# A change to a kernel

A Trainium2 kernel in raw Bass. Each change is traced through the code before it is run; then its result is given, and at the end why.

## The inputs

The reference program's inputs, by name, type and shape:

~~~text
x: float32 [4096, 128]
adj: float32 [4096, 4096]
L0_gnn_W: float32 [128, 128]
L0_gnn_b: float32 [128]
L1_gnn_W_msg: float32 [128, 128]
L1_gnn_b_msg: float32 [128]
L1_gnn_W_ih: float32 [384, 128]
L1_gnn_W_hh: float32 [384, 128]
L1_gnn_b_ih: float32 [384]
L1_gnn_b_hh: float32 [384]
L2_gnn_W_in: float32 [128, 128]
L2_gnn_W_out: float32 [128, 128]
L3_gnn_t: float32 [1]
L3_gnn_alpha: float32 [1]
L3_gnn_W: float32 [128, 128]
L3_gnn_b: float32 [128]
~~~

## The kernel

This version passes the check below.

~~~python
import concourse.bass as bass
from concourse import mybir
from contextlib import ExitStack
N = 4096
F = 128
P = 128
GC = 1024
NG = N // GC
GB = GC // P
NB = N // P
JB = 2
VU = GC // (JB * P)
NU = NB // JB
BANK = 512
CH = GC // BANK
CB = BANK // P
RAW = 4
SPLIT = 3
EPS = 1e-5
L0, L1, L2, L2T, L3 = range(5)
LAYER = [0, 1, 2, 2, 3]
def visits():
    out = []
    for i in range(NG):
        out += [(i, j, [], "rows") for j in range(i, NG)]
        out += [(i, j, [L0], "rows") for j in range(i)]
    out += [(2, 2, [L0], "cols"), (3, 3, [L0], "cols"), (2, 3, [L0], "cols"),
            (1, 1, [L0], "cols"), (1, 3, [L0, L1], "cols"), (1, 2, [L0, L1], "cols"),
            (0, 3, [L0, L1], "cols"), (0, 2, [L0, L1], "cols"), (0, 1, [L0, L1], "cols"), (0, 0, [L0], "cols")]
    out += [(1, 1, [L1], ""), (0, 0, [L1], ""), (1, 0, [L1], "cols"),
            (2, 1, [L1], "cols"), (2, 3, [L1], ""), (2, 2, [L1], ""), (2, 0, [L1, L2], "cols"),
            (3, 2, [L1], "cols"), (3, 0, [L1, L2], "cols"), (3, 1, [L1, L2], "cols"), (3, 3, [L1], "")]
    out += [(3, 0, [L2T], ""), (3, 1, [L2T], ""), (3, 2, [L2T], ""), (3, 2, [L2], ""), (3, 3, [L2T], ""),
            (3, 3, [L2], "")]
    out += [(2, j, [L2T], "") for j in range(NG)] + [(2, 1, [L2], ""), (2, 2, [L2], ""), (2, 3, [L2, L3], "")]
    out += [(1, j, [L2T], "") for j in range(NG)] + [(1, 3, [L2, L3], ""), (1, 2, [L2, L3], ""),
                                                     (1, 0, [L2], ""), (1, 1, [L2], "")]
    out += [(0, j, [L2T], "") for j in range(NG)] + [(0, 3, [L2, L3], ""), (0, 2, [L2, L3], ""),
                                                     (0, 1, [L2, L3], ""), (0, 0, [L2], "")]
    out += [(3, 3, [L3], ""), (3, 2, [L3], ""), (3, 1, [L3], ""), (3, 0, [L3], "")]
    out += [(2, 0, [L3], ""), (2, 1, [L3], ""), (2, 2, [L3], ""), (1, 0, [L3], ""), (1, 1, [L3], ""), (0, 0, [L3], "")]
    return out
VISITS = visits()
for _p in (L0, L1, L2, L2T, L3):
    assert sorted((g, j) for g, j, ps, _ in VISITS if _p in ps) == [(g, j) for g in range(NG) for j in range(NG)]
assert sorted((g, j) for g, j, _, s in VISITS if s == "cols") == [(g, j) for g in range(NG) for j in range(NG)]
SWEEP = NG * NG
UNITS = len(VISITS) * VU
PASS_ENDS = (SWEEP, SWEEP + 10, SWEEP + 21, len(VISITS) - 10, len(VISITS))
class Run:
    def __init__(self, p, g, first):
        self.p, self.g, self.first, self.last = p, g, first, first
    @property
    def closed(self):
        return (self.last + 1) * VU
def runs():
    out, open_run = [], {}
    for v, (g, _, products, _) in enumerate(VISITS):
        stage = sum(v >= end for end in PASS_ENDS)
        for p in products:
            if (p, g, stage) not in open_run:
                open_run[p, g, stage] = Run(p, g, v)
                out.append(open_run[p, g, stage])
            open_run[p, g, stage].last = v
    for r in out:
        same = [s for s in out if (s.p, s.g) == (r.p, r.g)]
        r.final = r is same[-1]
        r.has_partial = r.final and len(same) > 1
    freed = [-1, -1]
    before = [None, None]
    for v in range(len(VISITS)):
        for r in [r for r in out if r.first == v]:
            r.bank = min((0, 1), key=lambda b: freed[b])
            assert freed[r.bank] < v
            r.before = before[r.bank]
            before[r.bank], freed[r.bank] = r, r.last
    return out
RUNS = runs()
TURN_AT, PROJECT_AT = 1, 1
MSG_AT, GATES_AT, MIX_AT = (1, 6), (3, 8), (7, 12)
TAKE_AT, HIGH_AT = 2, 5
ACT_MSG_AT, ACT_GATES_AT, ACT_NEW_AT, GRU_HIGH_AT = (4, 9), (7, 12), (8, 13), 15
OWN_AT, ADD_OWN_AT, RESIDUAL_AT, NORM_AT, LOW_AT = 1, 3, 4, 5, 6
DVE_NEW_AT, DVE_MIX_AT, DVE_GRU_AT, GRU_NORM_AT, GRU_LOW_AT = (7, 12), (8, 13), (10, 14), 15, 16
SPAN = {L0: 4, L1: 12, L2: 4, L2T: 4, L3: 4}
TAIL = 18
class Epilogue:
    def __init__(self, run, start):
        self.run, self.p, self.g, self.start = run, run.p, run.g, start
        run.epilogue = self
def epilogues():
    out, free = [], 0
    for r in sorted((r for r in RUNS if r.final), key=lambda r: (r.last, r.p)):
        out.append(Epilogue(r, max(r.closed, free)))
        free = out[-1].start + SPAN[r.p]
    return out
EPILOGUES = epilogues()
def before(e, products):
    return sum(x.p in products for x in EPILOGUES[:EPILOGUES.index(e)])
PROJ = (L0, L2, L2T, L3)
SELF = (L0, L1, L3)
NORM = (L0, L1, L2)
NORM_OF = {(0, g): g for g in range(NG)}
for _e in EPILOGUES:
    if _e.p in NORM:
        NORM_OF[LAYER[_e.p] + 1, _e.g] = NG + before(_e, NORM)
SPLIT_NO = {}
for _u in range(UNITS):
    if VISITS[_u // VU][2]:
        SPLIT_NO[_u] = len(SPLIT_NO)
def splits_before(unit):
    return sum(u < unit for u in SPLIT_NO)
def takes(on_vector):
    out = {}
    for r in sorted(RUNS, key=lambda r: (take_unit(r), r.last, not r.final, r.p)):
        if r.has_partial == on_vector:
            out[r] = len(out)
    return out
def take_unit(r):
    return (r.epilogue.start if r.final and r.p != L1 else r.closed) + TAKE_AT
ACT_TAKES, DVE_TAKES = takes(False), takes(True)
W0, WMSG, WIH, WHH, WIN, WOUT, W3 = 0, 1, 2, 5, 8, 9, 10
NPAR = 11
WEIGHT = {L0: W0, L2: WIN, L2T: WOUT, L3: W3}
BR0, BR3 = 0, 1
BMSG, BIH, BHH = 0, 1, 4
NCOL = 7
def build_gnn(nc, x_in, a_rows, a_cols, params, rows, alpha, out):
    F32, F32R = mybir.dt.float32, mybir.dt.float32r
    ACT = mybir.ActivationFunctionType
    ALU = mybir.AluOpType
    AX = mybir.AxisListType
    ctx = ExitStack()
    with ctx:
        def sb(name, shape, dt=F32):
            return ctx.enter_context(nc.sbuf_tensor(name, shape, dt))
        def sem(name):
            return ctx.enter_context(nc.semaphore(name))
        raw = sb("raw", [P, RAW, JB * GC])
        a_high = sb("a_high", [P, SPLIT, JB * GC], F32R)
        a_low = sb("a_low", [P, SPLIT, JB * GC], F32R)
        x = sb("x", [P, NB, F])
        h_high = [sb(f"h_high{i}", [P, NB, F], F32R) for i in range(2)]
        h_low = [sb(f"h_low{i}", [P, NB, F], F32R) for i in range(2)]
        partial = [sb(f"partial{i}", [P, GC]) for i in range(NG)]
        par = sb("par", [P, NPAR * P + NCOL])
        cols = par[:, NPAR * P:]
        brow = sb("brow", [P, 2, F])
        alpha_col = sb("alpha_col", [P, 1])
        ybuf = sb("ybuf", [P, 2 * GC])
        y = ybuf[:, 0:GC]
        hsT = ybuf[:, GC:2 * GC]
        work = sb("work", [P, 2 * GC])
        tn = work[:, 0:GC]
        upd = work[:, GC:2 * GC]
        rrow = work[0:1, GC:2 * GC]
        msgT, gate_r, gate_z, new_n = (work[:, i * BANK:(i + 1) * BANK] for i in range(4))
        ident = sb("ident", [P, P])
        ones = sb("ones", [P, P])
        ones_r = sb("ones_r", [P, P], F32R)
        rsum = sb("rsum", [P, NB])
        csum = sb("csum", [P, NB])
        cpart = sb("cpart", [P, NG, NB])
        scale = {p: sb(f"scale{p}", [P, NB]) for p in PROJ}
        flag = sb("flag", [P, 2, NB])
        gbias = sb("gbias", [P, 2])
        one_m_a = sb("one_m_a", [P, 1])
        stats = sb("stats", [P, GB, 6])
        mv = sb("mv", [P, GB, 2])
        veps = sb("veps", [P, GB])
        rstd = sb("rstd", [P, GB])
        rscale = sb("rscale", [P, GB])
        mhalf = sb("mhalf", [P, GB])
        dplus = sb("dplus", [P, GB])
        dgrp = sb("dgrp", [P, GB])
        acc = ctx.enter_context(nc.psum_tensor("acc", [P, 2, GC], F32))
        E = ctx.enter_context(nc.psum_tensor("E", [P, 4, BANK], F32))
        def bank(i):
            return E[:, i, :]
        def banks(i):
            return E[:, i:i + 2, :].rearrange("p a b -> p (a b)")
        def w(i):
            return par[:, bass.ts(i, P)]
        def group(t, g):
            return t[:, g * GB:(g + 1) * GB, :]
        def blocks(flat):
            return flat.rearrange("p (b f) -> p b f", f=F)
        def partial_of(p, g):
            return partial[g - 2 if p == L2 else g]
        x_loaded = sem("x_loaded")
        params_in = sem("params_in")
        rows_in = sem("rows_in")
        consts = sem("consts")
        rounded = sem("rounded")
        landed = [sem(f"landed{i}") for i in range(RAW)]
        act_unit = sem("act_unit")
        dve_unit = sem("dve_unit")
        pe_unit = sem("pe_unit")
        act_take = sem("act_take")
        dve_take = sem("dve_take")
        rows_folded = sem("rows_folded")
        row_done = sem("row_done")
        row_copied = sem("row_copied")
        row_spread = sem("row_spread")
        rows_saved = sem("rows_saved")
        d_ready = sem("d_ready")
        small = sem("small")
        degrees_done = sem("degrees_done")
        stats_done = sem("stats_done")
        moments = sem("moments")
        var_ready = sem("var_ready")
        rstd_ready = sem("rstd_ready")
        rscale_ready = sem("rscale_ready")
        normed = sem("normed")
        high_ready = sem("high_ready")
        h_ready = sem("h_ready")
        bias_added = sem("bias_added")
        own_ready = sem("own_ready")
        self_turned = sem("self_turned")
        self_added = sem("self_added")
        selfT_ready = sem("selfT_ready")
        projected = sem("projected")
        biased = sem("biased")
        x_new = sem("x_new")
        msg_done = sem("msg_done")
        msg_ready = sem("msg_ready")
        gates_done = sem("gates_done")
        r_ready = sem("r_ready")
        z_ready = sem("z_ready")
        reset_done = sem("reset_done")
        new_sum = sem("new_sum")
        n_ready = sem("n_ready")
        mixing = sem("mixing")
        mixed = sem("mixed")
        mix_turned = sem("mix_turned")
        x_gru = sem("x_gru")
        stored = sem("stored")
        def wait(eng, semaphore, count):
            if count > 0:
                eng.wait_ge(semaphore, count)
        def sum_taken(eng, run):
            if run.has_partial:
                wait(eng, dve_take, DVE_TAKES[run] + 1)
            else:
                wait(eng, act_take, ACT_TAKES[run] + 1)
        def final_run(p, g):
            return next(r for r in RUNS if (r.p, r.g) == (p, g) and r.final)
        def partial_free(eng, r):
            if r.p == L1 and not r.has_partial and (r.g > 0 or r.final):
                if r.g > 0:
                    sum_taken(eng, final_run(L0, r.g))
            elif r.p == L2:
                wait(eng, msg_done, CH * (r.g - 2 + 1))
            elif r.p == L3 and r.g == 2:
                wait(eng, msg_done, CH * 3)
            elif r.p == L3:
                sum_taken(eng, final_run(L2, 3 if r.g == 1 else 2))
        def workspace_free(eng, e):
            wait(eng, rows_folded, NG)
            wait(eng, projected, before(e, PROJ))
            wait(eng, mixed, CH * before(e, (L1,)))
        block = ctx.enter_context(nc.Block())
        @block.sync
        def _(sp):
            for unit in range(UNITS):
                g, j, products, _ = VISITS[unit // VU]
                source = a_cols if products == [L2T] else a_rows
                wait(sp, dve_unit, unit - RAW + 1)
                sp.dma_start(raw[:, unit % RAW, :], source[g * NU + j * VU + unit % VU])\
                    .then_inc(landed[unit % RAW], 16)
                if unit == RAW:
                    sp.dma_start(x[:, :, :], x_in.rearrange("(b p) f -> p b f", p=P)).then_inc(x_loaded, 16)
                    sp.dma_start(par[:, :], params).then_inc(params_in, 16)
                    for r in range(2):
                        sp.dma_start(brow[:, r, :], rows[r:r + 1, :].partition_broadcast(P)).then_inc(rows_in, 16)
                    sp.dma_start(alpha_col[:, :], alpha.partition_broadcast(P)).then_inc(rows_in, 16)
            for e in EPILOGUES:
                if e.p == L3:
                    sp.wait_ge(x_new, before(e, PROJ) + 1)
                    sp.dma_start(out.rearrange("(b p) f -> p b f", p=P)[:, e.g * GB:(e.g + 1) * GB, :],
                                 group(x, e.g)).then_inc(stored, 16)
            sp.wait_ge(stored, 16 * NG)
        @block.gpsimd
        def _(pool):
            nc.gpsimd.memset(ones[:, :], 1.0).then_inc(consts, 1)
            nc.gpsimd.memset(mhalf[:, :], -0.5).then_inc(consts, 1)
            nc.gpsimd.memset(ident[:, :], 0.0).then_inc(consts, 1)
            pool.wait_ge(consts, 3)
            nc.gpsimd.affine_select(out=ident[:, :], in_=ident[:, :], compare_op=ALU.not_equal, fill=1.0,
                                    base=0, pattern=[[-1, P]], channel_multiplier=1).then_inc(consts, 1)
            def reciprocal_std(k):
                pool.wait_ge(var_ready, k + 1)
                nc.gpsimd.tensor_tensor(rstd[:, :], veps[:, :], mhalf[:, :], ALU.pow).then_inc(rstd_ready, 1)
            for g in range(NG):
                reciprocal_std(g)
                pool.wait_ge(rows_saved, g + 1)
                nc.gpsimd.tensor_tensor(dgrp[:, :], dplus[:, :], mhalf[:, :], ALU.pow).then_inc(d_ready, 1)
            with pool.Fori(NG, len(NORM_OF)) as k:
                reciprocal_std(k)
        @block.scalar
        def _(act):
            act.wait_ge(consts, 4)
            nc.scalar.copy(ones_r[:, :], ones[:, :]).then_inc(rounded, 1)
            def high_part(k, layer, g):
                act.wait_ge(normed, k + 1)
                nc.scalar.activation(group(h_high[layer % 2], g), blocks(tn), ACT.Relu).then_inc(high_ready, 1)
            def take(r):
                act.wait_ge(pe_unit, splits_before(r.closed))
                if r.final and r.p != L1:
                    workspace_free(act, r.epilogue)
                    target = hsT if r.p == L2 else y
                else:
                    partial_free(act, r)
                    target = partial_of(r.p, r.g)[:, :]
                if r.p == L3:
                    nc.scalar.activation(target, acc[:, r.bank, :], ACT.Copy, scale=alpha_col[:, 0:1])\
                        .then_inc(act_take, 1)
                else:
                    nc.scalar.copy(target, acc[:, r.bank, :]).then_inc(act_take, 1)
            def take_self(e):
                act.wait_ge(self_turned, before(e, SELF) + 1)
                workspace_free(act, e)
                nc.scalar.copy(hsT, banks(2)).then_inc(selfT_ready, 1)
            def message(e, q):
                act.wait_ge(msg_done, q + 1)
                wait(act, gates_done, q)
                act.wait_ge(h_ready, NG + before(e, NORM))
                nc.scalar.activation(msgT, bank(1), ACT.Relu, bias=cols[:, BMSG:BMSG + 1]).then_inc(msg_ready, 1)
            def gates(q):
                act.wait_ge(gates_done, q + 1)
                nc.scalar.activation(gate_r, bank(2), ACT.Sigmoid, bias=gbias[:, 0:1]).then_inc(r_ready, 1)
                nc.scalar.activation(gate_z, bank(3), ACT.Sigmoid, bias=gbias[:, 1:2]).then_inc(z_ready, 1)
            def new_state(q):
                act.wait_ge(new_sum, q + 1)
                nc.scalar.activation(new_n, new_n, ACT.Tanh, bias=cols[:, BIH + 2:BIH + 3]).then_inc(n_ready, 1)
            def epilogue(e, at):
                if at == TAKE_AT and e.p == L1:
                    take_self(e)
                if e.p == L1:
                    for c in range(CH):
                        q = CH * before(e, (L1,)) + c
                        if at == ACT_MSG_AT[c]:
                            message(e, q)
                        if at == ACT_GATES_AT[c]:
                            gates(q)
                        if at == ACT_NEW_AT[c]:
                            new_state(q)
                if e.p in NORM and at == (GRU_HIGH_AT if e.p == L1 else HIGH_AT):
                    high_part(NG + before(e, NORM), LAYER[e.p] + 1, e.g)
            for unit in range(UNITS + TAIL):
                for r in ACT_TAKES:
                    if take_unit(r) == unit:
                        take(r)
                for e in EPILOGUES:
                    epilogue(e, unit - e.start)
                for g in range(NG):
                    if unit == (g + 1) * NU + ROW_HIGH_AT:
                        high_part(g, 0, g)
                if unit not in SPLIT_NO:
                    continue
                g, j, _, sums = VISITS[unit // VU]
                s = SPLIT_NO[unit]
                act.wait_ge(landed[unit % RAW], 16 * (unit // RAW + 1))
                wait(act, pe_unit, s - SPLIT + 1)
                if sums == "cols":
                    for jb in range(JB):
                        b = j * GB + unit % VU * JB + jb
                        last = nc.scalar.activation(a_high[:, s % SPLIT, bass.ts(jb, GC)],
                                                    raw[:, unit % RAW, bass.ts(jb, GC)], ACT.Copy,
                                                    accum_out=cpart[:, g, b:b + 1])
                    last.then_inc(act_unit, 1)
                else:
                    nc.scalar.copy(a_high[:, s % SPLIT, :], raw[:, unit % RAW, :]).then_inc(act_unit, 1)
        @block.vector
        def _(dve):
            done = [0]
            def step(ins):
                done[0] += 1
                ins.then_inc(small, 1)
                dve.wait_ge(small, done[0])
            def statistics(k, g):
                wait(dve, h_ready, k)
                for b in range(GB):
                    last = nc.vector.bn_stats(stats[:, b, :], x[:, g * GB + b, :])
                last.then_inc(stats_done, 1)
                dve.wait_ge(stats_done, k + 1)
                for b in range(GB):
                    last = nc.vector.bn_aggr(mv[:, b, :], stats[:, b, :])
                last.then_inc(moments, 1)
                dve.wait_ge(moments, k + 1)
                nc.vector.tensor_scalar(veps[:, :], mv[:, :, 1], EPS, None, ALU.add).then_inc(var_ready, 1)
            def normalize(k, g):
                dve.wait_ge(rstd_ready, k + 1)
                factor = rstd
                if k < NG:
                    factor = rscale
                    dve.wait_ge(d_ready, g + 1)
                    nc.vector.tensor_tensor(rscale[:, :], rstd[:, :], dgrp[:, :], ALU.mult).then_inc(rscale_ready, 1)
                    dve.wait_ge(rscale_ready, k + 1)
                for b in range(GB):
                    last = nc.vector.tensor_scalar(tn[:, bass.ts(b, F)], x[:, g * GB + b, :], mv[:, b, 0:1],
                                                   factor[:, b:b + 1], ALU.subtract, ALU.mult)
                last.then_inc(normed, 1)
            def low_part(k, layer, g):
                dve.wait_ge(high_ready, k + 1)
                nc.vector.scalar_tensor_tensor(out=group(h_low[layer % 2], g), in0=blocks(tn), scalar=0.0,
                                               in1=group(h_high[layer % 2], g).bitcast(F32),
                                               op0=ALU.max, op1=ALU.subtract).then_inc(h_ready, 1)
            def own(e):
                layer = LAYER[e.p] % 2
                dve.wait_ge(h_ready, NORM_OF[LAYER[e.p], e.g] + 1)
                wait(dve, self_turned, before(e, SELF))
                wait(dve, mixed, CH * before(e, (L1,)))
                wait(dve, x_new, before(e, PROJ))
                nc.vector.tensor_tensor(blocks(upd), group(h_high[layer], e.g).bitcast(F32),
                                        group(h_low[layer], e.g).bitcast(F32), ALU.add).then_inc(own_ready, 1)
            def add_own(e):
                sum_taken(dve, e.run)
                dve.wait_ge(self_turned, before(e, SELF) + 1)
                if e.p == L3:
                    ins = nc.vector.scalar_tensor_tensor(out=y, in0=banks(2), scalar=one_m_a[:, 0:1], in1=y,
                                                         op0=ALU.mult, op1=ALU.add)
                else:
                    ins = nc.vector.tensor_tensor(y, y, banks(2), ALU.add)
                ins.then_inc(self_added, 1)
            def take(r):
                dve.wait_ge(pe_unit, splits_before(r.closed))
                if r.p == L1:
                    target = partial[r.g][:, :]
                else:
                    workspace_free(dve, r.epilogue)
                    target = hsT if r.p == L2 else y
                saved = next(s for s in RUNS if (s.p, s.g) == (r.p, r.g))
                dve.wait_ge(act_take, ACT_TAKES[saved] + 1)
                if r.p == L3:
                    nc.vector.scalar_tensor_tensor(out=target, in0=acc[:, r.bank, :], scalar=alpha_col[:, 0:1],
                                                   in1=partial_of(r.p, r.g)[:, :], op0=ALU.mult, op1=ALU.add)\
                        .then_inc(dve_take, 1)
                else:
                    nc.vector.tensor_tensor(target, acc[:, r.bank, :], partial_of(r.p, r.g)[:, :], ALU.add)\
                        .then_inc(dve_take, 1)
            def degrees():
                dve.wait_ge(rows_in, 48)
                dve.wait_ge(params_in, 16)
                a = alpha_col[:, 0:1]
                step(nc.vector.tensor_tensor(gbias[:, :], cols[:, BIH:BIH + 2], cols[:, BHH:BHH + 2], ALU.add))
                step(nc.vector.tensor_scalar(one_m_a[:, :], a, -1.0, 1.0, ALU.mult, ALU.add))
                deg, sc = scale[L3], scale[L3]
                step(nc.vector.tensor_scalar(deg[:, :], rsum[:, :], a, one_m_a[:, 0:1], ALU.mult, ALU.add))
                step(nc.vector.tensor_scalar(flag[:, 1, :], deg[:, :], 0.0, None, ALU.is_equal))
                step(nc.vector.tensor_tensor(flag[:, 0, :], deg[:, :], flag[:, 1, :], ALU.add))
                step(nc.vector.reciprocal(deg[:, :], flag[:, 0, :]))
                step(nc.vector.tensor_scalar(flag[:, 1, :], flag[:, 1, :], -1.0, 1.0, ALU.mult, ALU.add))
                step(nc.vector.tensor_tensor(sc[:, :], deg[:, :], flag[:, 1, :], ALU.mult))
                guarded_reciprocal(rsum, scale[L2])
            def guarded_reciprocal(deg, sc):
                step(nc.vector.tensor_scalar(flag[:, 0, :], deg[:, :], 0.0, None, ALU.is_gt))
                step(nc.vector.tensor_scalar(flag[:, 1, :], flag[:, 0, :], -1.0, 1.0, ALU.mult, ALU.add))
                step(nc.vector.tensor_tensor(flag[:, 0, :], flag[:, 0, :], deg[:, :], ALU.mult))
                step(nc.vector.tensor_tensor(flag[:, 0, :], flag[:, 0, :], flag[:, 1, :], ALU.add))
                nc.vector.reciprocal(sc[:, :], flag[:, 0, :]).then_inc(degrees_done, 1)
            def column_degrees():
                dve.wait_ge(act_unit, splits_before(COLUMNS_DONE))
                dve.wait_ge(degrees_done, 1)
                step(nc.vector.tensor_reduce(csum[:, :], cpart[:, :, :].rearrange("p g b -> p b g"), AX.X, ALU.add))
                guarded_reciprocal(csum, scale[L2T])
            def sweep_steps(g, at):
                if at == 0:
                    if g == 0:
                        dve.wait_ge(x_loaded, 16)
                        dve.wait_ge(rows_in, 48)
                    statistics(g, g)
                if at == ROW_COPY_AT:
                    dve.wait_ge(rows_folded, g + 1)
                    wait(dve, row_done, g)
                    nc.vector.tensor_copy(rrow, E[0:1, 0:2, :].rearrange("p a b -> p (a b)")).then_inc(row_copied, 1)
                if at == ROW_SAVE_AT:
                    dve.wait_ge(row_spread, g + 1)
                    nc.vector.tensor_copy(rsum[:, bass.ts(g, GB)], bank(2)[:, 0:GB])
                    nc.vector.tensor_scalar(dplus[:, :], bank(2)[:, 0:GB], 1.0, None, ALU.add).then_inc(rows_saved, 1)
                if at == ROW_NORM_AT:
                    normalize(g, g)
                    nc.vector.tensor_copy(scale[L0][:, bass.ts(g, GB)], dgrp[:, :])
                if at == ROW_LOW_AT:
                    low_part(g, 0, g)
                    nc.vector.tensor_tensor(group(x, g), group(x, g),
                                            brow[:, BR0, :].unsqueeze(1).to_broadcast([P, GB, F]), ALU.add)\
                        .then_inc(bias_added, 1)
            def residual(e):
                v = before(e, PROJ)
                xg = group(x, e.g)
                dve.wait_ge(projected, v + 1)
                dve.wait_ge(degrees_done, 2 if e.p == L2T else 1)
                if e.p == L0:
                    dve.wait_ge(bias_added, e.g + 1)
                for b in range(GB):
                    other = brow[:, BR3, :] if e.p == L3 else xg[:, b, :]
                    last = nc.vector.scalar_tensor_tensor(
                        out=upd[:, bass.ts(b, F)] if e.p == L3 else xg[:, b, :],
                        in0=bank(b // CB)[:, bass.ts(b % CB, P)],
                        scalar=scale[e.p][:, e.g * GB + b:e.g * GB + b + 1], in1=other, op0=ALU.mult, op1=ALU.add)
                if e.p == L3:
                    last.then_inc(biased, 1)
                    dve.wait_ge(biased, before(e, (L3,)) + 1)
                    last = nc.vector.scalar_tensor_tensor(out=xg, in0=blocks(upd), scalar=0.0, in1=xg,
                                                          op0=ALU.max, op1=ALU.add)
                last.then_inc(x_new, 1)
                dve.wait_ge(x_new, v + 1)
            def new_state(q):
                dve.wait_ge(r_ready, q + 1)
                nc.vector.scalar_tensor_tensor(out=new_n, in0=bank(0), scalar=cols[:, BHH + 2:BHH + 3], in1=gate_r,
                                               op0=ALU.add, op1=ALU.mult).then_inc(reset_done, 1)
                dve.wait_ge(reset_done, q + 1)
                nc.vector.tensor_tensor(new_n, new_n, bank(1), ALU.add).then_inc(new_sum, 1)
            def mix(q, c):
                dve.wait_ge(n_ready, q + 1)
                nc.vector.tensor_tensor(gate_r, hsT[:, bass.ts(c, BANK)], new_n, ALU.subtract).then_inc(mixing, 1)
                dve.wait_ge(mixing, 2 * q + 1)
                nc.vector.tensor_tensor(gate_r, gate_r, gate_z, ALU.mult).then_inc(mixing, 1)
                dve.wait_ge(mixing, 2 * q + 2)
                nc.vector.tensor_tensor(gate_r, gate_r, new_n, ALU.add).then_inc(mixed, 1)
            def gru_residual(q, g, c):
                xc = x[:, g * GB + c * CB:g * GB + (c + 1) * CB, :]
                dve.wait_ge(mix_turned, q + 1)
                nc.vector.tensor_tensor(xc, xc, blocks(bank(2)), ALU.add).then_inc(x_gru, 1)
            def epilogue(e, at):
                if e.p in SELF and at == OWN_AT:
                    own(e)
                if e.p in (L0, L3) and at == ADD_OWN_AT:
                    add_own(e)
                if e.p in PROJ and at == RESIDUAL_AT:
                    residual(e)
                if e.p == L1:
                    for c in range(CH):
                        q = CH * before(e, (L1,)) + c
                        if at == DVE_NEW_AT[c]:
                            new_state(q)
                        if at == DVE_MIX_AT[c]:
                            mix(q, c)
                        if at == DVE_GRU_AT[c]:
                            gru_residual(q, e.g, c)
                if e.p in NORM:
                    k = NG + before(e, NORM)
                    if at == (DVE_GRU_AT[-1] if e.p == L1 else RESIDUAL_AT):
                        if e.p == L1:
                            dve.wait_ge(x_gru, CH * (before(e, (L1,)) + 1))
                        statistics(k, e.g)
                    if at == (GRU_NORM_AT if e.p == L1 else NORM_AT):
                        normalize(k, e.g)
                    if at == (GRU_LOW_AT if e.p == L1 else LOW_AT):
                        low_part(k, LAYER[e.p] + 1, e.g)
            for unit in range(UNITS + TAIL):
                for r in DVE_TAKES:
                    if take_unit(r) == unit:
                        take(r)
                for e in EPILOGUES:
                    epilogue(e, unit - e.start)
                for g in range(NG):
                    sweep_steps(g, unit - (g + 1) * NU)
                if unit == SWEEP * VU + 8:
                    degrees()
                if unit == COLUMNS_DONE + SPLIT:
                    column_degrees()
                if unit >= UNITS:
                    continue
                g, j, products, _ = VISITS[unit // VU]
                new = raw[:, unit % RAW, :]
                dve.wait_ge(landed[unit % RAW], 16 * (unit // RAW + 1))
                if products:
                    s = SPLIT_NO[unit]
                    dve.wait_ge(act_unit, s + 1)
                    wait(dve, pe_unit, s - SPLIT + 1)
                    nc.vector.tensor_tensor(a_low[:, s % SPLIT, :], new, a_high[:, s % SPLIT, :].bitcast(F32),
                                            ALU.subtract).then_inc(dve_unit, 1)
                elif unit % NU == 0:
                    wait(dve, rows_folded, g)
                    nc.vector.tensor_copy(ybuf[:, :], new).then_inc(dve_unit, 1)
                else:
                    dve.wait_ge(dve_unit, unit)
                    nc.vector.tensor_tensor(ybuf[:, :], ybuf[:, :], new, ALU.add).then_inc(dve_unit, 1)
        @block.tensor
        def _(pe):
            pe.wait_ge(consts, 4)
            pe.wait_ge(rounded, 1)
            def fold_rows(g):
                pe.wait_ge(dve_unit, g * NU + (NG - g) * VU)
                wait(pe, row_copied, g)
                for c in range(CH):
                    for jb in range(JB):
                        last = nc.tensor.matmul(bank(c), ones[:, :], ybuf[:, jb * GC + c * BANK:jb * GC + (c + 1) * BANK],
                                                start=jb == 0, stop=g == 0 and jb == JB - 1)
                last.then_inc(rows_folded, 1)
            def spread_rows(g):
                pe.wait_ge(row_copied, g + 1)
                wait(pe, rows_saved, g)
                for b in range(GB):
                    last = nc.tensor.matmul(bank(2)[:, b:b + 1], rrow[:, bass.ts(b, P)], ones[0:1, 0:1],
                                            start=True, stop=True)
                last.then_inc(row_spread, 1)
            def turn_self(e):
                pe.wait_ge(rows_saved, NG)
                pe.wait_ge(own_ready, before(e, SELF) + 1)
                wait(pe, selfT_ready, before(e, (L1,)))
                wait(pe, self_added, before(e, (L0, L3)))
                wait(pe, z_ready, CH * before(e, (L1,)))
                wait(pe, x_gru, CH * before(e, (L1,)))
                for b in range(GB):
                    last = nc.tensor.transpose(bank(2 + b // CB)[:, bass.ts(b % CB, P)], upd[:, bass.ts(b, P)],
                                               ident[:, :])
                last.then_inc(self_turned, 1)
            def project(e):
                sum_taken(pe, e.run)
                wait(pe, x_new, before(e, PROJ))
                wait(pe, new_sum, CH * before(e, (L1,)))
                pe.wait_ge(row_copied, NG)
                if e.p in (L0, L3):
                    pe.wait_ge(self_added, before(e, (L0, L3)) + 1)
                source = hsT if e.p == L2 else y
                for b in range(GB):
                    last = nc.tensor.matmul(bank(b // CB)[:, bass.ts(b % CB, P)], source[:, bass.ts(b, P)],
                                            w(WEIGHT[e.p]), start=True, stop=True)
                last.then_inc(projected, 1)
            def message(e, q, c):
                sum_taken(pe, e.run)
                pe.wait_ge(x_new, before(e, PROJ))
                wait(pe, new_sum, q)
                nc.tensor.matmul(bank(1), w(WMSG), partial[e.g][:, bass.ts(c, BANK)], start=True, stop=True)\
                    .then_inc(msg_done, 1)
            def gates(e, q, c):
                m, h = msgT, hsT[:, bass.ts(c, BANK)]
                pe.wait_ge(selfT_ready, before(e, (L1,)) + 1)
                pe.wait_ge(msg_ready, q + 1)
                wait(pe, x_gru, q)
                for i in range(2):
                    nc.tensor.matmul(bank(2 + i), w(WIH + i), m, start=True, stop=False)
                    nc.tensor.matmul(bank(2 + i), w(WHH + i), h, start=False, stop=True)
                nc.tensor.matmul(bank(0), w(WHH + 2), h, start=True, stop=True)
                nc.tensor.matmul(bank(1), w(WIH + 2), m, start=True, stop=True).then_inc(gates_done, 1)
            def turn_mix(q):
                pe.wait_ge(mixed, q + 1)
                for b in range(CB):
                    last = nc.tensor.transpose(bank(2)[:, bass.ts(b, P)], gate_r[:, bass.ts(b, P)], ident[:, :])
                last.then_inc(mix_turned, 1)
            def epilogue(e, at):
                if e.p in SELF and at == TURN_AT:
                    turn_self(e)
                if e.p in PROJ and at == PROJECT_AT:
                    project(e)
                if e.p == L1:
                    for c in range(CH):
                        q = CH * before(e, (L1,)) + c
                        if at == MSG_AT[c]:
                            message(e, q, c)
                        if at == MIX_AT[c]:
                            turn_mix(q)
                        if at == GATES_AT[c]:
                            gates(e, q, c)
            def multiply(unit):
                v, k = unit // VU, unit % VU
                g, j, products, sums = VISITS[v]
                s = SPLIT_NO[unit]
                slot = s % SPLIT
                mine = [r for r in RUNS if r.p in products and r.g == g and r.first <= v <= r.last]
                for r in mine:
                    if k == 0:
                        pe.wait_ge(h_ready, NORM_OF[LAYER[r.p], j] + 1)
                    if k == 0 and v == r.first and r.before is not None:
                        sum_taken(pe, r.before)
                pe.wait_ge(act_unit, s + 1)
                def column(jb, c):
                    return slice(jb * GC + c * BANK, jb * GC + (c + 1) * BANK)
                for r in mine:
                    high, low = h_high[LAYER[r.p] % 2], h_low[LAYER[r.p] % 2]
                    for jb in range(JB):
                        b = j * GB + k * JB + jb
                        for part in (high, low):
                            for c in range(CH):
                                nc.tensor.matmul(acc[:, r.bank, bass.ts(c, BANK)], part[:, b, :],
                                                 a_high[:, slot, column(jb, c)],
                                                 start=v == r.first and k == 0 and jb == 0 and part is high,
                                                 stop=False)
                last_of_row = sums == "rows" and unit % NU == NU - 1
                if sums == "rows":
                    for jb in range(JB):
                        for c in range(CH):
                            nc.tensor.matmul(bank(c), ones_r[:, :], a_high[:, slot, column(jb, c)],
                                             start=False, stop=False)
                pe.wait_ge(dve_unit, unit + 1)
                if sums == "rows":
                    for jb in range(JB):
                        for c in range(CH):
                            last = nc.tensor.matmul(bank(c), ones_r[:, :], a_low[:, slot, column(jb, c)],
                                                    start=False, stop=last_of_row and jb == JB - 1)
                    if last_of_row:
                        last.then_inc(row_done, 1)
                for r in mine:
                    for jb in range(JB):
                        b = j * GB + k * JB + jb
                        for c in range(CH):
                            last = nc.tensor.matmul(acc[:, r.bank, bass.ts(c, BANK)],
                                                    h_high[LAYER[r.p] % 2][:, b, :], a_low[:, slot, column(jb, c)],
                                                    start=False, stop=v == r.last and k == VU - 1 and jb == JB - 1)
                last.then_inc(pe_unit, 1)
            for unit in range(UNITS + TAIL):
                for g in range(NG):
                    if unit == g * NU + (NG - g) * VU:
                        fold_rows(g)
                    if unit == (g + 1) * NU:
                        spread_rows(g)
                if unit == SWEEP * VU:
                    pe.wait_ge(params_in, 16)
                for e in EPILOGUES:
                    epilogue(e, unit - e.start)
                if unit in SPLIT_NO:
                    multiply(unit)
ROW_COPY_AT, ROW_SAVE_AT, ROW_NORM_AT, ROW_HIGH_AT, ROW_LOW_AT = 1, 2, 3, 3, 4
COLUMNS_DONE = VU * (1 + max(v for v, x in enumerate(VISITS) if x[3] == "cols"))
def kernel(**inputs):
    import numpy as np
    import concourse.bacc as bacc
    from concourse.bass_utils import run_bass_kernel_spmd
    def tiles(a):
        return np.ascontiguousarray(
            a.reshape(NU, JB, P, NG, GC).transpose(3, 0, 2, 1, 4).reshape(NG * NU, P, JB * GC))
    a = {k: np.asarray(v) for k, v in inputs.items()}
    params = np.concatenate([
        a["L0_gnn_W"].T, a["L1_gnn_W_msg"].T, a["L1_gnn_W_ih"].T, a["L1_gnn_W_hh"].T, a["L2_gnn_W_in"],
        a["L2_gnn_W_out"], a["L3_gnn_W"].T, a["L1_gnn_b_msg"][:, None], a["L1_gnn_b_ih"].reshape(3, F).T,
        a["L1_gnn_b_hh"].reshape(3, F).T], axis=1)
    arrays = {
        "x_in": np.ascontiguousarray(a["x"]), "a_rows": tiles(a["adj"].T), "a_cols": tiles(a["adj"]),
        "params": np.ascontiguousarray(params), "rows": np.stack([a["L0_gnn_b"], a["L3_gnn_b"]]),
        "alpha": a["L3_gnn_alpha"].reshape(1, 1),
    }
    nc = bacc.Bacc("TRN2", target_bir_lowering=False, num_devices=1)
    f32 = mybir.dt.float32
    aps = {k: nc.dram_tensor(k, v.shape, f32, kind="ExternalInput").ap() for k, v in arrays.items()}
    out = nc.dram_tensor("out", (N, F), f32, kind="ExternalOutput").ap()
    build_gnn(nc, out=out, **aps)
    r = run_bass_kernel_spmd(nc, [arrays], core_ids=[0])
    return r.results[0]["out"]
~~~

## The check

Each version is built for the chip and then run in the instruction-level simulator with its race detector on. The run must end, and the outputs must be finite and agree with the reference within bounds. A version can fail by a data race, a semaphore race, a deadlock, NaN or inf, wrong values, a read of memory that it has not written, or a refusal by the build. The simulator fills memory that was never written with NaN and refuses most reads of bytes that still belong to an earlier tile.

## Change 1, to the kernel above

~~~diff
--- before.py
+++ after.py
@@ -27,9 +27,9 @@
     out += [(2, 2, [L0], "cols"), (3, 3, [L0], "cols"), (2, 3, [L0], "cols"),
             (1, 1, [L0], "cols"), (1, 3, [L0, L1], "cols"), (1, 2, [L0, L1], "cols"),
             (0, 3, [L0, L1], "cols"), (0, 2, [L0, L1], "cols"), (0, 1, [L0, L1], "cols"), (0, 0, [L0], "cols")]
-    out += [(1, 1, [L1], ""), (0, 0, [L1], ""), (1, 0, [L1], "cols"),
-            (2, 1, [L1], "cols"), (2, 3, [L1], ""), (2, 2, [L1], ""), (2, 0, [L1, L2], "cols"),
-            (3, 2, [L1], "cols"), (3, 0, [L1, L2], "cols"), (3, 1, [L1, L2], "cols"), (3, 3, [L1], "")]
+    out += [(2, 1, [L1], "cols"), (2, 3, [L1], ""), (0, 0, [L1], ""), (1, 1, [L1], ""), (1, 0, [L1], "cols"),
+            (2, 2, [L1], ""), (3, 2, [L1], "cols"), (2, 0, [L1, L2], "cols"),
+            (3, 0, [L1, L2], "cols"), (3, 3, [L1], ""), (3, 1, [L1, L2], "cols")]
     out += [(3, 0, [L2T], ""), (3, 1, [L2T], ""), (3, 2, [L2T], ""), (3, 2, [L2], ""), (3, 3, [L2T], ""),
             (3, 3, [L2], "")]
     out += [(2, j, [L2T], "") for j in range(NG)] + [(2, 1, [L2], ""), (2, 2, [L2], ""), (2, 3, [L2, L3], "")]
@@ -46,6 +46,7 @@
 assert sorted((g, j) for g, j, _, s in VISITS if s == "cols") == [(g, j) for g in range(NG) for j in range(NG)]
 SWEEP = NG * NG
 UNITS = len(VISITS) * VU
+SAVED_AFTER = {(L1, 3, 2)}
 PASS_ENDS = (SWEEP, SWEEP + 10, SWEEP + 21, len(VISITS) - 10, len(VISITS))
 class Run:
     def __init__(self, p, g, first):
@@ -55,13 +56,15 @@
         return (self.last + 1) * VU
 def runs():
     out, open_run = [], {}
-    for v, (g, _, products, _) in enumerate(VISITS):
+    for v, (g, j, products, _) in enumerate(VISITS):
         stage = sum(v >= end for end in PASS_ENDS)
         for p in products:
             if (p, g, stage) not in open_run:
                 open_run[p, g, stage] = Run(p, g, v)
                 out.append(open_run[p, g, stage])
             open_run[p, g, stage].last = v
+            if (p, g, j) in SAVED_AFTER:
+                del open_run[p, g, stage]
     for r in out:
         same = [s for s in out if (s.p, s.g) == (r.p, r.g)]
         r.final = r is same[-1]
@@ -77,13 +80,13 @@
     return out
 RUNS = runs()
 TURN_AT, PROJECT_AT = 1, 1
-MSG_AT, GATES_AT, MIX_AT = (1, 6), (3, 8), (7, 12)
-TAKE_AT, HIGH_AT = 2, 5
-ACT_MSG_AT, ACT_GATES_AT, ACT_NEW_AT, GRU_HIGH_AT = (4, 9), (7, 12), (8, 13), 15
-OWN_AT, ADD_OWN_AT, RESIDUAL_AT, NORM_AT, LOW_AT = 1, 3, 4, 5, 6
-DVE_NEW_AT, DVE_MIX_AT, DVE_GRU_AT, GRU_NORM_AT, GRU_LOW_AT = (7, 12), (8, 13), (10, 14), 15, 16
-SPAN = {L0: 4, L1: 12, L2: 4, L2T: 4, L3: 4}
-TAIL = 18
+MSG_AT, GATES_AT, MIX_AT = (1, 5), (3, 7), (7, 11)
+TAKE_AT, HIGH_AT = 2, 6
+ACT_MSG_AT, ACT_GATES_AT, ACT_NEW_AT, GRU_HIGH_AT = (4, 8), (7, 11), (8, 12), 14
+OWN_AT, ADD_OWN_AT, RESIDUAL_AT, NORM_AT, LOW_AT = 1, 3, 4, 5, 7
+DVE_NEW_AT, DVE_MIX_AT, DVE_GRU_AT, GRU_NORM_AT, GRU_LOW_AT = (7, 11), (8, 12), (10, 13), 14, 15
+SPAN = {L0: 4, L1: 11, L2: 4, L2T: 4, L3: 4}
+TAIL = 19
 class Epilogue:
     def __init__(self, run, start):
         self.run, self.p, self.g, self.start = run, run.p, run.g, start
@@ -661,15 +664,14 @@
                 s = SPLIT_NO[unit]
                 slot = s % SPLIT
                 mine = [r for r in RUNS if r.p in products and r.g == g and r.first <= v <= r.last]
+                pe.wait_ge(act_unit, s + 1)
+                def column(jb, c):
+                    return slice(jb * GC + c * BANK, jb * GC + (c + 1) * BANK)
                 for r in mine:
                     if k == 0:
                         pe.wait_ge(h_ready, NORM_OF[LAYER[r.p], j] + 1)
                     if k == 0 and v == r.first and r.before is not None:
                         sum_taken(pe, r.before)
-                pe.wait_ge(act_unit, s + 1)
-                def column(jb, c):
-                    return slice(jb * GC + c * BANK, jb * GC + (c + 1) * BANK)
-                for r in mine:
                     high, low = h_high[LAYER[r.p] % 2], h_low[LAYER[r.p] % 2]
                     for jb in range(JB):
                         b = j * GB + k * JB + jb
~~~

### Trace

1. The hunks, in order.
 - `VISITS`, pass 3: reorders the eleven L1 visits. This changes which runs hold which `acc` bank and when each run closes.
 - `SAVED_AFTER = {(L1, 3, 2)}`: new name.
 - `runs()`: drops the open run after that visit, so L1 group 3 gets two runs; touches `partial[3]`, `act_take`, `dve_take`.
 - Timing constants: L1 epilogue packed from 12 to 11 units, the second chunk's steps mostly one earlier, `HIGH_AT` and `LOW_AT` one later, `TAIL` 19. No buffer is added.
 - `multiply`: the `act_unit` wait moves above the `h_ready` and `sum_taken` waits, and the two loops over `mine` merge.

2. Visit numbers. The sweep is v0–15 and pass 2 is v16–25. Pass 3 is now v26 (2,1), v27 (2,3), v28 (0,0), v29 (1,1), v30 (1,0), v31 (2,2), v32 (3,2), v33 (2,0), v34 (3,0), v35 (3,3), v36 (3,1). With the five L1 visits of pass 2, each group has j = 0..3 once. The "cols" set is 10 + 6 = 16, with (2,1), (1,0), (3,2), (2,0), (3,0), (3,1) from this pass. Both asserts hold.

3. Banks. Pass 2 ends with `freed = [25, 24]`. L1 g2 (v26–33) takes bank 1. L1 g0 (v28), L1 g1 (v29–30), L1 g3 first run (v32) and L2 g2 (v33) take bank 0 in turn. At v34 both banks were freed at 33, so L1 g3's second run takes bank 0 and L2 g3 bank 1. `assert freed[r.bank] < v` holds each time.

4. Does the split run of L1 g3 save and restore properly? Run A is v32, not final, so ACT takes it at unit 132 + 2 = 134 into `partial[3]`. `partial_free` has it wait for the final L0 g3 sum. Run B (v34–36) is final with `has_partial` true, so DVE adds it at unit 150, and `saved = next(...)` picks run A, the first of the two. `dve.wait_ge(act_take, ACT_TAKES[saved] + 1)` orders the read after the write. L2 g2 and g3 save into `partial[0]` and `partial[1]` behind `msg_done` 2 and 4. No clash here.

5. How far may engines run apart? In `multiply(u)`, PE needs `act_unit` and `dve_unit` for u. ACT and DVE, for unit u, need `pe_unit` of unit u - 3 (`s - SPLIT + 1`). So with PE stopped in its epilogue code at the start of unit t (units up to t - 1 done), DVE can finish unit t + 2 and arrive at the start of unit t + 3, but no further. Something PE awaits at t may therefore stand in DVE's code at t + 3 at the latest, provided nothing ahead of it there needs unit t itself.

6. Epilogue starts, from `max(r.closed, free)`. L0: g3 at 72, g2 at 76, g1 at 88, g0 at 104. L1 g0 closes at 29·4 = 116 and starts there, free at 127. L1 g1 closes at 124, starts 127. L1 g2 closes at 136, starts 138. L1 g3 closes at 148, starts 149.

7. The later `LOW_AT = 7`: L0 parts are ready on DVE at 79, 83, 95, 111. PE first needs them at v20 (unit 80), v21 (84), v24 (96), v28 (112). All four stand before or at the needing unit. Layer 2 low parts come at 116 + 15 = 131, 142, 153, 164, needed at 132 (v33), 144 (v36), 156 (v39), 164 (v41). The last is level with PE's unit, inside the reach of step 5.

8. The moved `act_unit` wait in `multiply`. PE at unit 116 (v29) waits `sum_taken` of L1 g0, taken by DVE at 118. The earlier `act_unit` wait asks for unit 116, which ACT needs only unit 113 for. DVE reaches 118 after units 116 and 117, which need 113 and 114. The reorder brings no new cycle; the second run's waits merely fall after the first run's matmuls.

9. Now the L1 epilogue of g0, s = 116, chunk q = 0 then q = 1. PE: `turn_self` and message 0 at 117, `gates` 0 at 119, message 1 at 121. At 123 the loop over c gives `turn_mix(0)` (`MIX_AT[0] = 7`), then `gates(e, 1, 1)` (`GATES_AT[1] = 7`, formerly 8). `turn_mix(0)` waits `mixed` 1, done by DVE at 124, within reach: its inputs are ACT's gates at 123 and tanh at 124, both fed by PE's `gates` 0 at 119.

10. `gates` for q = 1 runs `wait(pe, x_gru, q)`, so PE at the start of unit 123 needs `x_gru >= 1`. The only increment to 1 is `gru_residual(0, ...)`, at DVE `DVE_GRU_AT[0] = 10`, unit 126. That is exactly t + 3. Can DVE arrive? Unit 125 needs `pe_unit` of unit 122, already done, and `act_unit` of 125, for which ACT likewise needs 122. ACT's message 1 at 124 needs `msg_done` 2 from PE's 121. DVE does arrive at the start of unit 126.

11. Does anything precede `gru_residual` at DVE's unit 126? The loop runs takes before epilogues: `for r in DVE_TAKES: if take_unit(r) == unit: take(r)`. L1 g1's final run is v29–30, with an earlier run at v20–21, so it has a partial and belongs to DVE. Its `take_unit` is `r.closed + TAKE_AT` = 124 + 2 = 126. This take stands ahead of the residual in the same queue.

12. That take begins `dve.wait_ge(pe_unit, splits_before(r.closed))`. Split units before 124: six sweep visits with products (v7, v10, v11, v13, v14, v15) give 24, and units 64–123 give 60, total 84. The 84th increment is the end of `multiply(123)`. PE issues `multiply(123)` only after its epilogue code for unit 123, where it is held at `x_gru >= 1`; `pe_unit` stays at 83.

13. The cycle is closed: PE waits `x_gru` 1 from DVE, DVE waits `pe_unit` 84 from PE. No other instruction increments either semaphore. ACT then stops at unit 126, which needs unit 123, and the loads stop behind `dve_unit`. With `GATES_AT[1] = 8`, unit 123 would have been multiplied before the `x_gru` wait, so the old constant carried the missing unit of slack.

14. Remaining epilogues. For L1 g1, s = 127, DVE at 137 has no take (L1 g2 has no partial and is ACT's, at 138). For L1 g2, s = 138, DVE at 148 has none (L1 g3 is at 150). The adjacency of epilogues: `own` of the next stands at s' + 12, after the previous `mix` of chunk 1 in the same DVE unit; `turn_self` waits `x_gru` from s' + 13, one unit ahead. Those hold.

15. Weighing: the order faults looked for in the split run, the banks and the moved wait are closed. The cycle of steps 10–13 depends on program order and counts alone, so it is met on every schedule. No earlier race or bad read was found before unit 123. The forecast is that the kernel will stop at PE unit 123 and DVE unit 126, a deadlock.

Verdict before the run: it deadlocks (chance of passing: 3 in 100).

### Result

The version deadlocked.

~~~text
DeadlockException: Deadlock detected!
simulate(): machine quiescent with 44 timeline(s) still parked — deadlock:
  core 0 I-1062: parked on SemWait { wait: SyncWait { sync_type: semaphore, id: 111, ant_name: Some("pe_unit"), wait_mode: sem_ge_imm, wait_value: Some(84), wait_reg: None }, receive_overhead_ns: 8 }
  core 0 I-2643: parked on SemWait { wait: SyncWait { sync_type: semaphore, id: 111, ant_name: Some("pe_unit"), wait_mode: sem_ge_imm, wait_value: Some(84), wait_reg: None }, receive_overhead_ns: 11 }
  core 0 I-314: parked on SemWait { wait: SyncWait { sync_type: semaphore, id: 110, ant_name: Some("dve_unit"), wait_mode: sem_ge_imm, wait_value: Some(127), wait_reg: None }, receive_overhead_ns: 0 }
  core 0 I-5749: parked on SemWait { wait: SyncWait { sync_type: semaphore, id: 149, ant_name: Some("x_gru"), wait_mode: sem_ge_imm, wait_value: Some(1), wait_reg: None }, receive_overhead_ns: 29 }
[cut]
~~~

## Trying a fix

Steps 10 to 13 found this fault. I-5749 is the PE wait for `x_gru` 1 in the second chunk's `gates`; the `pe_unit` 84 waits fit the DVE take and ACT's unit 126, and `dve_unit` 127 is the load's. A repair must put `gru_residual(0)` ahead of that take.

~~~diff
--- before.py
+++ after.py
@@ -85,5 +85,5 @@
 ACT_MSG_AT, ACT_GATES_AT, ACT_NEW_AT, GRU_HIGH_AT = (4, 8), (7, 11), (8, 12), 14
 OWN_AT, ADD_OWN_AT, RESIDUAL_AT, NORM_AT, LOW_AT = 1, 3, 4, 5, 7
-DVE_NEW_AT, DVE_MIX_AT, DVE_GRU_AT, GRU_NORM_AT, GRU_LOW_AT = (7, 11), (8, 12), (10, 13), 14, 15
+DVE_NEW_AT, DVE_MIX_AT, DVE_GRU_AT, GRU_NORM_AT, GRU_LOW_AT = (7, 11), (8, 12), (9, 13), 14, 15
 SPAN = {L0: 4, L1: 11, L2: 4, L2T: 4, L3: 4}
 TAIL = 19
~~~

The first residual moves to DVE unit 125, before the take at 126. It needs `mix_turned` 1, which PE issues at 123 ahead of `gates`, from a mix at DVE 124, so no circle remains. In the other three L1 epilogues it stands at 136, 147 and 158, where no DVE take precedes it. Counts and buffers stay the same. The remaining risk is a later race or wait that the early stop hid in the new visit order. Chance of passing: 88 in 100.

The patched version passed the check.

The run confirms that the earlier residual ends the deadlock and that no hidden race or wrong value shows in the simulator; the patched version was not run on a chip. The patch cures the fault and adds no wait. It gives up one of the two units between DVE's mix and residual of the first chunk. Setting the second `GATES_AT` entry back to 8 would also break the circle, though it was not run alone. A repair therefore need not put `gru_residual(0)` ahead of the take, as the text before the patch says it must.

## Why change 1 failed

A program-order queue cannot pass a blocked wait, so an increment placed behind a wait that needs the waiting engine's held work never comes. This follows from the code's waits; the Trainium skill's page "Debugging Trainium Hangs" lists unsatisfiable semaphore waits among hang causes. Before the change, the epilogue of L1 g0 started at unit 112. PE met the second chunk's `gates` at 120 and DVE's residual stood at 122, with no DVE take in that unit: the take of L1 g1 stood at 118 and needed only the units before 116. The new visit order put that take in the residual's unit, and the earlier `GATES_AT` held back the unit that the take needs; the fault needs both. A chip would hang on the same waits (not run).

The trace in hindsight. The forecast was right, and steps 10 to 13 decided it. Recounted, the starts 116, 127, 138 and 149, the bank choices, the 84 split units and the reach of three units agree with the code. The message's `dve_unit` 127 supports step 10's claim that DVE arrives at unit 126. The patched version keeps the split run, the banks and the moved `act_unit` wait, and its pass supports closing those doubts in the simulator.

To carry over. When a change to a software-pipelined kernel moves a step of one engine, or reorders the work that places the steps, find where the other engine supplies what each waiting step needs. Then read every wait ahead of the supplier in that engine's queue, those in its own unit included, and count whether any needs the unit now held back or a later one.
